# A change to a kernel

A Trainium2 kernel in Tile. Each change is traced through the code before it is run; then its result is given, and at the end why.

## The kernel

This version passes the check below.

~~~python
import itertools
from contextlib import ExitStack, nullcontext
import concourse.bass as bass
import concourse.tile as tile
from concourse import mybir
from concourse._compat import with_exitstack
from concourse.bass import ts
from concourse.masks import make_identity
FP = mybir.dt.float32
AF = mybir.ActivationFunctionType
ALU = mybir.AluOpType
AX = mybir.AxisListType
P = 128
LN_EPS = 1e-5
ATT_EPS = 1e-6
@with_exitstack
def block_kernel(
    ctx: ExitStack,
    tc: tile.TileContext,
    x: bass.AP,
    wq: bass.AP,
    wk: bass.AP,
    wv: bass.AP,
    wo: bass.AP,
    bq: bass.AP,
    bk: bass.AP,
    bv: bass.AP,
    bo: bass.AP,
    w_in: bass.AP,
    w1: bass.AP,
    w_out: bass.AP,
    w2: bass.AP,
    wg: bass.AP,
    we: bass.AP,
    gb: bass.AP,
    eb: bass.AP,
    out: bass.AP,
):
    nc = tc.nc
    B, S, D = x.shape
    G = wg.shape[1]
    E = we.shape[1]
    EG = E // G
    HID = w_out.shape[0]
    DH = 16
    KD = D // P
    KH = HID // P
    NT = S // P
    assert G == 2 and EG == 4 and D == 256 and S == 512
    PAIRS = [(g * EG + i, g * EG + i + d) for g in range(G) for d in range(1, EG) for i in range(EG - d)]
    NP = len(PAIRS)
    GP = NP // G
    TT = B * NT
    TILES = TT + NP - 1
    LINE = [0, 1, 2, 3, 0, 2, 1, 3]
    SPOT = [0, 1, 2, 4, 6, 3]
    NL = len(LINE)
    BASE = D + 2
    ROW = HID + BASE
    SURE, STEP = 67, 4
    AHEAD = 3
    TG = 8
    TR = 5
    assert TT % TG == 0
    const = ctx.enter_context(tc.tile_pool(name="const", bufs=1))
    wp = ctx.enter_context(tc.tile_pool(name="weights", bufs=1))
    keep = ctx.enter_context(tc.tile_pool(name="keep", bufs=1))
    work = ctx.enter_context(tc.tile_pool(name="work", bufs=2))
    one = ctx.enter_context(tc.tile_pool(name="one", bufs=1))
    small = ctx.enter_context(tc.tile_pool(name="small", bufs=2))
    dram = ctx.enter_context(tc.tile_pool(name="dram", bufs=1, space=bass.MemoryType.DRAM))
    ps_mm = ctx.enter_context(tc.tile_pool(name="ps_mm", bufs=6, space=bass.MemoryType.PSUM))
    ps_y = ctx.enter_context(tc.tile_pool(name="ps_y", bufs=2, space=bass.MemoryType.PSUM))
    h_d = dram.tile([TT * P, ROW], FP, name="h_d")
    xn_d = [dram.tile([S, D], FP, name=f"xn_d_{i}") for i in range(2)]
    q_d = [dram.tile([S, D], FP, name=f"q_d_{i}") for i in range(2)]
    out_rows = out.rearrange("b s d -> (b s) d")
    x_all, kk_all, qq_all, xn_all = (
        keep.tile([P, 2, NT, D], FP, name=f"{n}_all") for n in ("x", "kk", "qq", "xn")
    )
    hs_all = keep.tile([P, KH, S], FP, name="hs_all")
    def load_x(b, pieces=1):
        xt = x_all[:, b % 2]
        n = NT // pieces
        for i in range(pieces):
            nc.sync.dma_start(
                out=xt[:, ts(i, n), :], in_=x[b, ts(i, n * P), :].rearrange("(t p) d -> p t d", p=P)
            )
        return xt
    Q = 32
    NQ = P // Q
    def by_quadrant(a):
        return a.rearrange("p (q c i) -> p c q i", q=NQ, i=Q)
    eps_sb = const.tile([P, 1], FP)
    nc.gpsimd.memset(eps_sb, LN_EPS)
    ident = const.tile([P, P], FP)
    make_identity(nc, ident)
    root = const.tile([P, 1], FP)
    nc.scalar.activation(root, eps_sb, AF.Sqrt)
    xs = {0: load_x(0, NT)}
    KR = D + E + G
    wkr_sb = wp.tile([P, KD, KR], FP)
    nc.scalar.dma_start(out=wkr_sb[:, :, 0:D], in_=wk.rearrange("(p c) f -> p c f", p=P))
    nc.gpsimd.dma_start(out=wkr_sb[:, :, D : D + E], in_=we.rearrange("(p c) e -> p c e", p=P))
    nc.gpsimd.dma_start(out=wkr_sb[:, :, D + E : KR], in_=wg.rearrange("(p c) e -> p c e", p=P))
    wq_sb = wp.tile([P, KD, D], FP)
    nc.scalar.dma_start(out=wq_sb, in_=wq.rearrange("(p c) f -> p c f", p=P))
    bkr_sb = const.tile([P, KR], FP)
    nc.gpsimd.dma_start(out=bkr_sb[:, 0:D], in_=bk.partition_broadcast(P))
    nc.gpsimd.dma_start(out=bkr_sb[:, D : D + E], in_=eb.partition_broadcast(P))
    nc.gpsimd.dma_start(out=bkr_sb[:, D + E : KR], in_=gb.partition_broadcast(P))
    bq_sb = const.tile([P, D], FP)
    nc.gpsimd.dma_start(out=bq_sb, in_=bq.partition_broadcast(P))
    bv_sb = const.tile([P, KD], FP)
    for q in range(NQ):
        nc.gpsimd.dma_start(
            out=bv_sb[ts(q, Q)], in_=bv[ts(q, KD * Q)].rearrange("(c i) -> i c", i=Q)
        )
    bo_sb = const.tile([P, D], FP)
    nc.gpsimd.dma_start(out=bo_sb, in_=bo.partition_broadcast(P))
    if B > 1:
        xs[1] = load_x(1)
    w1_sb = wp.tile([P, KD, 2 * HID], FP)
    nc.sync.dma_start(out=w1_sb, in_=w1.rearrange("(p c) f -> p c f", p=P))
    win_sb = wp.tile([P, KD, 2 * HID], FP)
    nc.sync.dma_start(out=win_sb, in_=w_in.rearrange("(p c) f -> p c f", p=P))
    wv_sb = wp.tile([P, KD, D], FP)
    for k in range(KD):
        for c in range(KD):
            nc.sync.dma_start(
                out=wv_sb[:, k, ts(c, P)].rearrange("p (q i) -> p q i", i=Q), in_=by_quadrant(wv[ts(k, P), :])[:, c]
            )
    wo_sb = wp.tile([P, KD, D], FP)
    for q in range(NQ):
        nc.sync.dma_start(
            out=wo_sb[ts(q, Q)], in_=wo[ts(q, KD * Q), :].rearrange("(c i) d -> i c d", i=Q)
        )
    wout_sb = wp.tile([P, KH, D], FP)
    nc.sync.dma_start(out=wout_sb, in_=w_out.rearrange("(c p) d -> p c d", p=P))
    w2_sb = wp.tile([P, KH, G * NL * D], FP)
    def load_expert(i):
        W = HID // NQ
        for q in range(NQ):
            tc.keep_in_program_order(nc.sync.dma_start(
                out=w2_sb[ts(q, Q), :, ts(i, D)],
                in_=w2[ts(q, W), i // NL * EG + LINE[i % NL], :].rearrange("(c j) d -> j c d", j=Q),
            ))
    ones = const.tile([P, P], FP)
    nc.gpsimd.memset(ones, 1.0)
    headmask = const.tile([P, P], FP)
    nc.gpsimd.affine_select(
        out=headmask, in_=ones, pattern=[[-DH, P // DH], [0, DH]],
        compare_op=ALU.is_ge, fill=0.0, base=0, channel_multiplier=1,
    )
    nc.gpsimd.affine_select(
        out=headmask, in_=headmask, pattern=[[DH, P // DH], [0, DH]],
        compare_op=ALU.is_ge, fill=0.0, base=DH - 1, channel_multiplier=-1,
    )
    before = const.tile([P, P], FP)
    nc.gpsimd.affine_select(
        out=before, in_=ones, pattern=[[1, P]],
        compare_op=ALU.is_gt, fill=0.0, base=0, channel_multiplier=-1,
    )
    place = const.tile([P, NT * G, EG], FP)
    for j in range(EG):
        nc.gpsimd.memset(place[:, :, j : j + 1], float(j))
    BF = mybir.dt.bfloat16
    count = const.tile([P, P], BF)
    nc.gpsimd.iota(count, pattern=[[1, P]], base=0, channel_multiplier=0,
                   allow_small_or_imprecise_dtypes=True)
    number = const.tile([P, TT], BF)
    nc.gpsimd.iota(number, pattern=[[1, TT]], base=1, channel_multiplier=0,
                   allow_small_or_imprecise_dtypes=True)
    row = const.tile([P, 1], FP)
    nc.gpsimd.iota(row, pattern=[[0, 1]], base=0, channel_multiplier=1,
                   allow_small_or_imprecise_dtypes=True)
    first_slot = const.tile([P, TR], FP)
    nc.gpsimd.iota(first_slot, pattern=[[P, TR]], base=0, channel_multiplier=TR * P,
                   allow_small_or_imprecise_dtypes=True)
    steps = const.tile([P, NP], FP)
    spots = [(g * NL + i) * D for g in range(G) for i in SPOT]
    for c in range(NP):
        nc.gpsimd.memset(steps[:, c : c + 1], float(spots[c] - (spots[c - 1] if c else 0)))
    hot = keep.tile([P, TT, NP], BF)
    ahead_of = keep.tile([P, TT + 1, NP], BF)
    nc.gpsimd.memset(ahead_of[:, 0, :], 0.0)
    last_xn, last_copy = [], []
    def turn(to, rows, tag, b, parts):
        blocks = work.tile([P, S // Q, KD * Q], FP, tag="blocks", name=f"{tag}_{b}")
        for q in range(NQ):
            nc.sync.dma_start(
                out=blocks[ts(q, Q)],
                in_=rows[:, ts(q, KD * Q)].rearrange("(n j) m -> j n m", j=Q),
            )
        def place():
            return nc.vector.transpose(
                to.rearrange("p c (n j) -> p n c j", j=Q),
                blocks.rearrange(f"p n {parts} -> p n c i", i=Q),
            )
        return place
    def normalize(b):
        xt = xs[b]
        st = small.tile([P, NT, 6], FP, tag="st", name=f"st_{b}")
        mv = small.tile([P, NT, 2], FP, tag="mv", name=f"mv_{b}")
        sd = small.tile([P, NT], FP, tag="sd", name=f"sd_{b}")
        rs = small.tile([P, NT], FP, tag="rs", name=f"rs_{b}")
        xn = xn_all[:, b % 2]
        n = 1 if b == 0 else NT
        made = []
        for g in range(0, NT, n):
            with tc.issue_after(last_xn[-1].ins) if last_xn else nullcontext():
                for t in range(g, g + n):
                    nc.vector.bn_stats(out=st[:, t, :], in_=xt[:, t, :])
            for t in range(g, g + n):
                nc.vector.bn_aggr(out=mv[:, t, :], in_=st[:, t, :])
            with tc.issue_after(last_copy[-1].ins) if last_copy else nullcontext():
                nc.scalar.activation(sd[:, g : g + n], mv[:, g : g + n, 1], AF.Sqrt, bias=eps_sb)
            nc.vector.reciprocal(rs[:, g : g + n], sd[:, g : g + n])
            for t in range(g, g + n):
                made.append(nc.vector.tensor_scalar(
                    xn[:, t, :], xt[:, t, :], mv[:, t, 0:1], rs[:, t : t + 1],
                    ALU.subtract, ALU.mult,
                ))
        last_xn[:] = made[-1:]
        xnT = work.tile([P, KD, S], FP, tag="xnT", name=f"xnT_{b}")
        if b < 2:
            for t in range(NT):
                pt = ps_mm.tile([P, KD, P], FP, tag="mm", name=f"pt_{b}_{t}")
                for c in range(KD):
                    nc.tensor.transpose(
                        pt[:, c, :], xn[:, t, :].rearrange("p (m c) -> p c m", c=KD)[:, c], ident
                    )
                last_copy.append(nc.scalar.copy(xnT[:, :, ts(t, P)], pt))
            return xn, xnT, None
        last_copy.clear()
        nc.sync.dma_start(out=xn_d[b % 2].rearrange("(t p) d -> p t d", p=P), in_=xn)
        return xn, xnT, turn(xnT, xn_d[b % 2], "xb", b, "(i c)")
    def residual(b):
        res = work.tile([P, NT, BASE], FP, tag="res", name=f"res_{b}")
        nc.gpsimd.tensor_tensor(
            res[:, :, 0:D], xs.pop(b), bo_sb.unsqueeze(1).to_broadcast([P, NT, D]), ALU.add
        )
        return res
    def feature_map(b, y, tag):
        low = one.tile([P, NT, D], FP, tag="low", name=f"{tag}_{b}")
        nc.vector.tensor_scalar(low, y, 0.0, None, ALU.min)
        nc.scalar.activation(low, low, AF.Exp)
        nc.vector.scalar_tensor_tensor(y, y, 0.0, low, ALU.max, ALU.add)
    def project(b, xnT):
        kk = kk_all[:, b % 2]
        qq = qq_all[:, b % 2]
        lg = small.tile([P, NT, E + G], FP, tag="lg", name=f"lg_{b}")
        for t in range(NT):
            pk = ps_mm.tile([P, KR], FP, tag="mm", name=f"pk_{b}_{t}")
            for k in range(KD):
                nc.tensor.matmul(
                    pk, lhsT=xnT[:, k, ts(t, P)], rhs=wkr_sb[:, k, :],
                    start=(k == 0), stop=(k == KD - 1),
                )
            nc.vector.tensor_tensor(kk[:, t, :], pk[:, 0:D], bkr_sb[:, 0:D], ALU.add)
            nc.vector.tensor_tensor(lg[:, t, :], pk[:, D:KR], bkr_sb[:, D:KR], ALU.add)
        feature_map(b, kk, "km")
        for t2 in range(0, NT, 2):
            pq = ps_mm.tile([P, 2, D], FP, tag="mm", name=f"pq_{b}_{t2}")
            for t in (0, 1):
                for k in range(KD):
                    nc.tensor.matmul(
                        pq[:, t, :], lhsT=xnT[:, k, ts(t2 + t, P)], rhs=wq_sb[:, k, :],
                        start=(k == 0), stop=(k == KD - 1),
                    )
            nc.vector.tensor_tensor(
                qq[:, t2 : t2 + 2, :], pq, bq_sb.unsqueeze(1).to_broadcast([P, 2, D]), ALU.add
            )
        feature_map(b, qq, "qm")
        return qq, kk, lg
    def route(b, lg, res):
        def tl(n, tag):
            return small.tile([P, NT, n], FP, tag=tag, name=f"{tag}_{b}")
        def grouped(a):
            return a.rearrange("p t (g e) -> p t g e", g=G)
        def spread(a):
            return a.unsqueeze(3).to_broadcast([P, NT, G, EG])
        mx = tl(G + 1, "mx")
        nc.vector.tensor_reduce(mx[:, :, 0:G], grouped(lg[:, :, 0:E]), AX.X, ALU.max)
        nc.vector.tensor_reduce(mx[:, :, G : G + 1], lg[:, :, E : E + G], AX.X, ALU.max)
        ex = tl(E + G, "ex")
        nc.vector.tensor_tensor(
            grouped(ex[:, :, 0:E]), grouped(lg[:, :, 0:E]), spread(mx[:, :, 0:G]), ALU.subtract
        )
        nc.vector.tensor_tensor(
            ex[:, :, E : E + G], lg[:, :, E : E + G],
            mx[:, :, G : G + 1].to_broadcast([P, NT, G]), ALU.subtract,
        )
        nc.scalar.activation(ex, ex, AF.Exp)
        sm = tl(G + 1, "sm")
        nc.vector.tensor_reduce(sm[:, :, 0:G], grouped(ex[:, :, 0:E]), AX.X, ALU.add)
        nc.vector.tensor_reduce(sm[:, :, G : G + 1], ex[:, :, E : E + G], AX.X, ALU.add)
        nc.vector.reciprocal(sm, sm)
        gm = tl(G, "gm")
        e0, e1 = ex[:, :, E : E + 1], ex[:, :, E + 1 : E + 2]
        nc.vector.tensor_tensor(gm[:, :, 0:1], e0, e1, ALU.is_ge)
        nc.vector.tensor_tensor(gm[:, :, 1:2], e0, e1, ALU.is_lt)
        pe = tl(E, "pe")
        nc.vector.tensor_tensor(
            grouped(pe), grouped(ex[:, :, 0:E]), spread(sm[:, :, 0:G]), ALU.mult
        )
        pf = pe.rearrange("p t (g e) -> p (t g) e", g=G)
        wins = small.tile([P, NT * G, EG], FP, tag="wins", name=f"wins_{b}")
        beats = small.tile([P, NT * G, EG - 1], FP, tag="beats", name=f"beats_{b}")
        nc.gpsimd.tensor_copy(wins, place)
        for s in range(1, EG):
            n = EG - s
            nc.vector.tensor_tensor(beats[:, :, 0:n], pf[:, :, 0:n], pf[:, :, s:EG], ALU.is_ge)
            nc.vector.tensor_tensor(wins[:, :, 0:n], wins[:, :, 0:n], beats[:, :, 0:n], ALU.add)
            nc.vector.tensor_tensor(
                wins[:, :, s:EG], wins[:, :, s:EG], beats[:, :, 0:n], ALU.subtract
            )
        sel = small.tile([P, NT * G, EG], FP, tag="sel", name=f"sel_{b}")
        nc.vector.scalar_tensor_tensor(
            sel, wins, EG - 2.5, gm.rearrange("p t g -> p (t g)").unsqueeze(2).to_broadcast([P, NT * G, EG]),
            ALU.is_ge, ALU.mult,
        )
        nc.vector.tensor_tensor(
            pe, pe, sm[:, :, G : G + 1].to_broadcast([P, NT, E]), ALU.mult
        )
        mine = hot[:, ts(b, NT), :]
        marks = mine.rearrange("p t (g c) -> p (t g) c", g=G)
        parts = small.tile([P, 2, NT * G, GP], FP, tag="parts", name=f"parts_{b}")
        c = 0
        for d in range(1, EG):
            n = EG - d
            nc.vector.tensor_tensor(
                marks[:, :, c : c + n], sel[:, :, 0:n], sel[:, :, d:EG], ALU.mult
            )
            i, j = (0, 1) if d < EG - 1 else (1, 0)
            nc.vector.tensor_tensor(
                parts[:, i, :, c : c + n], marks[:, :, c : c + n], pf[:, :, 0:n], ALU.mult
            )
            nc.vector.tensor_tensor(
                parts[:, j, :, c : c + n], marks[:, :, c : c + n], pf[:, :, d:EG], ALU.mult
            )
            c += n
        for i in range(2):
            nc.vector.tensor_reduce(
                res[:, :, D + i : D + i + 1],
                parts[:, i].rearrange("p (t g) c -> p t (g c)", g=G), AX.X, ALU.add,
            )
        for t in range(b * NT, (b + 1) * NT):
            nc.gpsimd.tensor_tensor(ahead_of[:, t + 1, :], ahead_of[:, t, :], hot[:, t, :], ALU.add)
    def between(b, n):
        if b + 2 >= B:
            for _ in range(n or 0):
                next(steps_of_order)
    def hidden_rows(b, xnT, then):
        for t in range(NT):
            halves = []
            for half in range(2):
                ph = ps_mm.tile([P, HID], FP, tag="mm", name=f"phr_{b}_{t}_{half}")
                for k in range(KD):
                    nc.tensor.matmul(
                        ph, lhsT=xnT[:, k, ts(t, P)], rhs=w1_sb[:, k, ts(half, HID)],
                        start=(k == 0), stop=(k == KD - 1),
                    )
                halves.append(ph)
            sa = work.tile([P, HID], FP, tag="sa", name=f"sa_hr_{b}_{t}")
            nc.scalar.activation(sa, halves[0], AF.Silu)
            hr = work.tile([P, HID], FP, tag="hr", name=f"hr_{b}_{t}", bufs=3)
            nc.vector.tensor_tensor(hr, halves[1], sa, ALU.mult)
            nc.sync.dma_start(out=h_d[ts(b * NT + t, P), 0:HID], in_=hr)
            between(b, then(t))
    def hidden(b, xnT):
        h = hs_all
        made = []
        for f in range(KH):
            halves = []
            for half in range(2):
                ph = ps_mm.tile([P, S], FP, tag="mm", name=f"phs_{b}_{f}_{half}")
                for k in range(KD):
                    nc.tensor.matmul(
                        ph, lhsT=win_sb[:, k, ts(half * KH + f, P)], rhs=xnT[:, k, :],
                        start=(k == 0), stop=(k == KD - 1),
                    )
                halves.append(ph)
            sa = work.tile([P, S], FP, tag="sa", name=f"sa_hs_{b}_{f}")
            made.append((
                nc.scalar.activation(sa, halves[0], AF.Silu),
                nc.vector.tensor_tensor(h[:, f, :], halves[1], sa, ALU.mult),
            ))
        return h, made
    def key_sum(b, kk):
        k2 = one.tile([P, 2, D], FP, tag="k2", name=f"k2_{b}")
        nc.gpsimd.tensor_tensor(k2, kk[:, 0:2, :], kk[:, 2:4, :], ALU.add)
        nc.gpsimd.tensor_tensor(k2[:, 0, :], k2[:, 0, :], k2[:, 1, :], ALU.add)
        pks = ps_mm.tile([P, D], FP, tag="mm", name=f"pks_{b}")
        nc.tensor.matmul(pks, lhsT=ones, rhs=k2[:, 0, :], start=True, stop=True)
        ksb = work.tile([P, D], FP, tag="ksb", name=f"ksb_{b}")
        nc.vector.tensor_copy(ksb, pks)
        return ksb
    def summarize(b, xn, kk):
        pxk = ps_mm.tile([P, KD, D], FP, tag="mm", name=f"pxk_{b}")
        for c in range(KD):
            for t in range(NT):
                nc.tensor.matmul(
                    pxk[:, c, :], lhsT=xn[:, t, ts(c, P)], rhs=kk[:, t, :],
                    start=(t == 0), stop=(t == NT - 1),
                )
        xk = one.tile([P, KD, D], FP, tag="xk", name=f"xk_{b}")
        nc.scalar.copy(xk, pxk)
        return xk
    def mix(b, xk, ksb):
        pvk = ps_mm.tile([P, KD, P], FP, tag="mm", name=f"pvk_{b}")
        for c in range(KD):
            for k in range(KD):
                nc.tensor.matmul(
                    pvk[:, c, :], lhsT=wv_sb[:, k, ts(c, P)],
                    rhs=by_quadrant(xk[:, k, :])[:, c],
                    start=(k == 0), stop=(k == KD - 1),
                )
        vk = one.tile([P, KD, P], FP, tag="vk", name=f"vk_{b}")
        for c in range(KD):
            nc.vector.scalar_tensor_tensor(
                vk[:, c, :].rearrange("p (q i) -> p q i", i=Q), by_quadrant(ksb)[:, c],
                bv_sb[:, c : c + 1], pvk[:, c, :].rearrange("p (q i) -> p q i", i=Q),
                ALU.mult, ALU.add,
            )
        nc.vector.tensor_tensor(
            vk, vk, headmask.unsqueeze(1).to_broadcast([P, KD, P]), ALU.mult
        )
        pm = ps_mm.tile([P, KD, D], FP, tag="mm", name=f"pm_{b}")
        for c in range(KD):
            nc.tensor.matmul(
                pm[:, c, :], lhsT=vk[:, c, :], rhs=wo_sb[:, c, :], start=True, stop=True
            )
        kvo = one.tile([P, KD, D], FP, tag="kvo", name=f"kvo_{b}")
        nc.scalar.copy(kvo, pm)
        return kvo
    def attend(b, qq, ksb):
        H = D // DH
        qk = one.tile([P, NT, D], FP, tag="low", name=f"qk_{b}")
        nc.vector.tensor_tensor(qk, qq, ksb.unsqueeze(1).to_broadcast([P, NT, D]), ALU.mult)
        rz = small.tile([P, NT * H], FP, tag="rz", name=f"rz_{b}")
        nc.vector.tensor_reduce(
            rz, qk.rearrange("p t (h e) -> p (t h) e", e=DH), AX.X, ALU.add
        )
        nc.vector.tensor_scalar(rz, rz, ATT_EPS, None, ALU.max)
        nc.vector.reciprocal(rz, rz)
        nc.vector.tensor_tensor(
            qq.rearrange("p t (h e) -> p (t h) e", e=DH),
            qq.rearrange("p t (h e) -> p (t h) e", e=DH),
            rz.unsqueeze(2).to_broadcast([P, NT * H, DH]), ALU.mult,
        )
        nc.sync.dma_start(out=q_d[b % 2].rearrange("(t p) d -> p t d", p=P), in_=qq)
        qT = one.tile([P, KD, S], FP, tag="qT", name=f"qT_{b}")
        return qT, turn(qT, q_d[b % 2], "qb", b, "(c i)")
    def outputs(b, t, qT, kvo, hs):
        if b + 2 < B:
            po = ps_y.tile([P, D], FP, tag="py", name=f"po_{b}_{t}")
        else:
            po = ps_mm.tile([P, D], FP, tag="mm", name=f"po_{b}_{t}")
        parts = [(hs[:, f, ts(t, P)], wout_sb[:, f, :]) for f in range(KH)]
        parts += [(qT[:, c, ts(t, P)], kvo[:, c, :]) for c in range(KD)]
        for i, (a, w) in enumerate(parts):
            nc.tensor.matmul(po, lhsT=a, rhs=w, start=(i == 0), stop=(i == len(parts) - 1))
        return po
    def gather(b, res, qT, kvo, hs, placed, then):
        for t in range(NT):
            po = outputs(b, t, qT, kvo, hs)
            with tc.issue_after(placed.ins) if placed and t > 1 else nullcontext():
                nc.vector.tensor_tensor(res[:, t, 0:D], po, res[:, t, 0:D], ALU.add)
            nc.sync.dma_start(out=h_d[ts(b * NT + t, P), HID:ROW], in_=res[:, t, :])
            between(b, then(t))
    def order():
        I32, U32 = mybir.dt.int32, mybir.dt.uint32
        total = keep.tile([P, NP], FP)
        nc.vector.tensor_copy(total, ahead_of[:, TT, :])
        pc = ps_mm.tile([P, 2 * NP], FP, tag="mm", name="pc")
        tc.keep_in_program_order(
            nc.tensor.matmul(pc[:, 0:NP], lhsT=before, rhs=total, start=True, stop=True)
        )
        nc.tensor.matmul(pc[:, NP:], lhsT=ones, rhs=total, start=True, stop=True)
        pcs = keep.tile([P, 2 * NP], FP)
        nc.vector.tensor_copy(pcs, pc)
        ci = keep.tile([P, NP], I32)
        nc.vector.tensor_scalar(ci, pcs[:, NP:], float(P - 1), None, ALU.add)
        nc.vector.tensor_scalar(ci, ci, 7, 7, ALU.arith_shift_right, ALU.logical_shift_left)
        PAD = 8
        runs = [keep.tile([P, PAD + NP], FP, name=f"runs_{i}") for i in range(2)]
        for r in runs:
            nc.gpsimd.memset(r, 0.0)
        nc.vector.tensor_copy(runs[0][:, PAD:], ci)
        for i, d in enumerate((1, 2, 4, 8)):
            a, r = runs[i % 2], runs[(i + 1) % 2]
            nc.vector.tensor_tensor(r[:, PAD:], a[:, PAD:], a[:, PAD - d : PAD - d + NP], ALU.add)
        starts = runs[0][:, PAD - 1 : PAD - 1 + NP]
        off = keep.tile([P, NP], FP)
        nc.vector.tensor_tensor(off, pcs[:, 0:NP], starts, ALU.add)
        sl = one.tile([P, TT, NP], FP, tag="low", name="sl")
        nc.vector.tensor_tensor(
            sl, ahead_of[:, 0:TT, :], off.unsqueeze(1).to_broadcast([P, TT, NP]), ALU.add
        )
        nc.vector.tensor_tensor(sl, sl, hot, ALU.mult)
        slot = keep.tile([P, TT], I32)
        slf = keep.tile([P, TT], FP)
        nc.vector.tensor_reduce(slf, sl, AX.X, ALU.add)
        nc.vector.tensor_copy(slot, slf)
        part = keep.tile([P, 2, TT], I32)
        nc.vector.tensor_scalar(part[:, 0, :], slot, P - 1, None, ALU.bitwise_and)
        nc.vector.tensor_scalar(part[:, 1, :], slot, 7, None, ALU.arith_shift_right)
        place_of = keep.tile([P, 2, TT], BF)
        nc.vector.tensor_copy(place_of, part)
        at = keep.tile([P, TR, NP], FP)
        nc.vector.tensor_tensor(
            at, starts.unsqueeze(1).to_broadcast([P, TR, NP]),
            first_slot.unsqueeze(2).to_broadcast([P, TR, NP]), ALU.is_le,
        )
        nc.vector.tensor_tensor(
            at, steps.unsqueeze(1).to_broadcast([P, TR, NP]), at, ALU.mult
        )
        of = keep.tile([P, TR], FP)
        nc.vector.tensor_reduce(of, at, AX.X, ALU.add)
        where = keep.tile([P, TR], I32)
        nc.vector.tensor_copy(where, of)
        yield
        pi = ps_y.tile([P, 2 * TILES], FP, tag="py", name="pi")
        los = x_all.rearrange("p b t d -> p (b t d)").bitcast(BF).rearrange("p (n t j) -> p n t j", t=TG, j=P)
        his = [
            a[:, B % 2].rearrange("p t d -> p (t d)").bitcast(BF)[:, 0 : TG * 2 * TILES].rearrange(
                "p (t i n) -> p t i n", t=TG, i=2
            )
            for a in (qq_all, kk_all, xn_all)
        ]
        def marks(g):
            row_of, tile_of = (place_of[:, i, ts(g, TG)].unsqueeze(2) for i in range(2))
            lo, hi = los[:, g % 4], his[g % 3]
            nc.vector.tensor_tensor(
                lo, count.unsqueeze(1).to_broadcast([P, TG, P]), row_of.to_broadcast([P, TG, P]),
                ALU.is_equal,
            )
            at_tile = one.tile([P, TG, TILES], BF, tag="at_tile", name=f"at_tile_{g}")
            nc.vector.tensor_tensor(
                at_tile, count[:, 0:TILES].unsqueeze(1).to_broadcast([P, TG, TILES]),
                tile_of.to_broadcast([P, TG, TILES]), ALU.is_equal,
            )
            nc.vector.tensor_tensor(
                hi[:, :, 0, :], at_tile,
                number[:, ts(g, TG)].unsqueeze(2).to_broadcast([P, TG, TILES]), ALU.mult,
            )
            nc.vector.tensor_scalar(hi[:, :, 1, :], at_tile, row, None, ALU.mult)
        def add(g):
            for t in range(TG):
                tc.keep_in_program_order(nc.tensor.matmul(
                    pi, lhsT=los[:, g % 4, t, :], rhs=his[g % 3][:, t].rearrange("p i n -> p (i n)"),
                    start=(g + t == 0), stop=(g * TG + t == TT - 1),
                ))
        for g in range(TT // TG + 2):
            if g > 1:
                add(g - 2)
                yield
            if g < TT // TG:
                marks(g)
                yield
        pis = keep.tile([P, 2, TILES], FP)
        nc.vector.tensor_copy(pis.rearrange("p i n -> p (i n)"), pi)
        free = keep.tile([P, TILES], FP)
        nc.vector.tensor_scalar(free, pis[:, 0, :], 0.0, float(2 * TT * P), ALU.is_equal, ALU.mult)
        tok = keep.tile([P, TILES], FP)
        nc.vector.scalar_tensor_tensor(
            tok, pis[:, 0, :], float(P), pis[:, 1, :], ALU.mult, ALU.add
        )
        filled = keep.tile([1, 1], I32)
        nc.vector.tensor_scalar(
            filled, runs[0][0:1, PAD + NP - 1 : PAD + NP], 1.0 / P, None, ALU.mult
        )
        source = keep.tile([P, TILES], U32)
        nc.vector.tensor_scalar(source, tok, float(-P), 0.0, ALU.add, ALU.max)
        goal = keep.tile([P, TILES], U32)
        nc.vector.scalar_tensor_tensor(goal, tok, float(-P), free, ALU.add, ALU.add)
        yield source, goal, where, filled
    regs = []
    rows_of = [a.rearrange("p a b c -> p (a b c)") for a in (qq_all, x_all, kk_all, xn_all)]
    class Tiles:
        def __init__(self, tiles, source, goal, where):
            self.tiles, self.source, self.goal, self.where = tiles, source, goal, where
            self.n = len(tiles)
        def rows(self):
            hg = rows_of[self.tiles[0] // 2 % len(rows_of)][:, 0 : 2 * ROW]
            self.hg = hg.rearrange("p (n r) -> p n r", n=2)
            for j, i in enumerate(self.tiles):
                nc.gpsimd.indirect_dma_start(
                    out=self.hg[:, j], out_offset=None, in_=h_d,
                    in_offset=bass.IndirectOffsetOnAxis(ap=self.source[:, i : i + 1], axis=0),
                )
            return self
        def turn(self, after=(None, None)):
            n, W = self.n, HID // NQ
            behind = [(lambda i=i: tc.issue_after(i.ins)) if i else nullcontext for i in after]
            self.hT = work.tile([P, KH, 2 * P], FP, tag="xnT", name=f"hT_{self.tiles[0]}")
            to = self.hT.rearrange("p c (n a j) -> p n c a j", n=2, a=NQ)[:, 0:n]
            near = 1
            there = work.tile([P, NQ - near, 2, W], FP, tag="blocks", name=f"hb_{self.tiles[0]}")
            for a in range(near, NQ):
                for q in range(NQ):
                    with behind[0]():
                        nc.scalar.copy(
                            there[ts(q, Q), a - near, 0:n, :], self.hg[ts(a, Q), 0:n, ts(q, W)]
                        )
            for a in range(near):
                for q in range(NQ):
                    with behind[1]():
                        nc.vector.transpose(
                            to[ts(q, Q), :, :, a, :],
                            self.hg[ts(a, Q), 0:n, ts(q, W)].rearrange("p n (c i) -> p n c i", i=Q),
                        )
            for a in range(near, NQ):
                with behind[1]():
                    nc.vector.transpose(
                        to[:, :, :, a, :],
                        there[:, a - near, 0:n, :].rearrange("p n (c i) -> p n c i", i=Q),
                    )
            return self
        def sums(self):
            for j, i in enumerate(self.tiles):
                if i % TR == 0:
                    _, regs[:] = nc.values_load_multi_w_load_instructions(
                        self.where[i // TR : i // TR + 1, :], engines=[mybir.EngineType.PE],
                        min_val=0, max_val=(G * NL - 2) * D,
                        skip_runtime_bounds_check_because="a sum of steps up to one of the pairs, whatever the counts",
                    )
                py = ps_mm.tile([P, 2, D], FP, tag="mm", name=f"py_{i}")
                for f in range(KH):
                    nc.tensor.matmul(
                        py.rearrange("p j d -> p (j d)"), lhsT=self.hT[:, f, ts(j, P)],
                        rhs=w2_sb[:, f, bass.ds(regs[i % TR], 2 * D)],
                        start=(f == 0), stop=(f == KH - 1),
                    )
                base = self.hg[:, j, HID:ROW]
                y = work.tile([P, D], FP, tag="y", name=f"y_{i}", bufs=4)
                nc.vector.scalar_tensor_tensor(
                    y, py[:, 0, :], base[:, D : D + 1], base[:, 0:D], ALU.mult, ALU.add
                )
                nc.vector.scalar_tensor_tensor(
                    y, py[:, 1, :], base[:, D + 1 : D + 2], y, ALU.mult, ALU.add
                )
                stored = nc.gpsimd.indirect_dma_start(
                    out=out_rows,
                    out_offset=bass.IndirectOffsetOnAxis(ap=self.goal[:, i : i + 1], axis=0),
                    in_=y, in_offset=None, bounds_check=TT * P - 1, oob_is_err=False,
                )
                tc.declare_no_dep(stored.ins, group="out", reason="no two tiles write to the same row")
                tc.add_to_no_dep_group("out", stored.ins)
    def front(b, xnT):
        res = residual(b)
        qq, kk, lg = project(b, xnT)
        route(b, lg, res)
        return res, qq, kk
    waiting = list(range(G * NL))
    normed = {0: normalize(0)}
    fronts = {0: front(0, normed[0][1])}
    normed[1] = normalize(1)
    queries = {}
    xs[2] = load_x(2)
    for b in range(B):
        xn, xnT, _ = normed.pop(b)
        res, qq, kk = fronts.pop(b)
        if b + 1 < B:
            fronts[b + 1] = front(b + 1, normed[b + 1][1])
        if b + 2 == B:
            nc.sync.dma_start(
                out=h_d[ts(b + 1, S), HID:ROW].rearrange("(t p) h -> p t h", p=P), in_=fronts[b + 1][0]
            )
            steps_of_order = order()
        if b + 1 == B:
            hidden_rows(b, xnT, dict.fromkeys(range(NT), 2).get)
            *lists, filled = next(steps_of_order)
            tiles = [Tiles(list(range(i, min(i + 2, SURE))), *lists) for i in range(0, SURE, 2)]
        xk = summarize(b, xn, kk)
        if b == 0:
            sums = key_sum(0, kk)
            queries[0] = attend(0, qq, sums)
        if b + 2 < B:
            normed[b + 2] = normalize(b + 2)
        if b + 3 < B:
            xs[b + 3] = load_x(b + 3)
        if b + 1 < B:
            hidden_rows(b, xnT, {2: 1}.get)
        ksb, (qT, turned) = sums, queries.pop(b)
        turned()
        if b + 1 < B:
            sums = key_sum(b + 1, fronts[b + 1][2])
            queries[b + 1] = attend(b + 1, fronts[b + 1][1], sums)
        if b + 2 == B:
            next(steps_of_order)
        if b + 1 == B:
            for w in tiles[:AHEAD]:
                w.rows()
        hs, made = hidden(b, xnT)
        kvo = mix(b, xk, ksb)
        if b + 2 == B:
            next(steps_of_order)
        if b + 1 < B:
            gather(b, res, qT, kvo, hs, normed[b + 2][2]() if b + 2 < B else None, {0: 2, 1: 2, 3: 2}.get)
        for e in waiting[: 2 if b + 1 < B else G * NL]:
            load_expert(e)
        waiting = waiting[2:]
    n = nc.values_load(
        filled, min_val=TT, max_val=TILES,
        skip_runtime_bounds_check_because="whole tiles for all tokens, a part of a tile more for a pair",
    )
    for i, w in enumerate(tiles[: AHEAD - 1]):
        w.turn(made[2 * i + 1])
    for g, w in enumerate(tiles):
        if g + AHEAD < len(tiles):
            tiles[g + AHEAD].rows()
        if g + AHEAD - 1 < len(tiles):
            tiles[g + AHEAD - 1].turn()
        w.sums()
    def rest(i):
        if i < TILES:
            with tc.If(n > i):
                more = [
                    Tiles(list(range(j, min(j + 2, TILES))), *lists)
                    for j in range(i, min(i + STEP, TILES), 2)
                ]
                for w in more:
                    w.rows().turn()
                for w in more:
                    w.sums()
                rest(i + STEP)
    rest(SURE)
    for half, queue in enumerate((nc.sync, nc.scalar)):
        far = work.tile([P, 2, D], FP, tag="hr", name=f"far_{half}", bufs=3)
        queue.dma_start(
            out=far, in_=out[B - 1, ts(half, 2 * P), :].rearrange("(t p) d -> p t d", p=P)
        )
        for j in range(2):
            t = 2 * half + j
            po = outputs(B - 1, t, qT, kvo, hs)
            y = work.tile([P, D], FP, tag="y", name=f"last_{t}", bufs=4)
            nc.vector.tensor_tensor(y, po, far[:, j], ALU.add)
            (nc.sync, nc.scalar)[t % 2].dma_start(out=out[B - 1, ts(t, P), :], in_=y)
def kernel(**inputs):
    import numpy as np
    import concourse.bacc as bacc
    from concourse.bass_utils import run_bass_kernel_spmd
    attn = {k[len("L0_attn_"):]: np.asarray(v) for k, v in inputs.items() if k.startswith("L0_attn_")}
    ffn = {k[len("L0_ffn_"):]: np.asarray(v) for k, v in inputs.items() if k.startswith("L0_ffn_")}
    x = attn["inputs_q"]
    given = {
        "x": x,
        "wq": attn["Wq"], "wk": attn["Wk"], "wv": attn["Wv"], "wo": attn["Wo"],
        "bq": attn["bq"], "bk": attn["bk"], "bv": attn["bv"], "bo": attn["bo"],
        "w_in": ffn["w_in"].T, "w1": ffn["w1"].T, "w_out": ffn["w_out"].T,
        "w2": ffn["w2"].transpose(2, 0, 1),
        "wg": ffn["wg"].T, "we": ffn["we"].T, "gb": ffn["gb"], "eb": ffn["eb"],
    }
    nc = bacc.Bacc("TRN2", target_bir_lowering=False, num_devices=1)
    arrays, aps = {}, {}
    for name, a in given.items():
        a = np.ascontiguousarray(a)
        arrays[f"in_{name}"] = a
        aps[name] = nc.dram_tensor(
            f"in_{name}", a.shape, mybir.dt.from_np(a.dtype), kind="ExternalInput"
        ).ap()
    aps["out"] = nc.dram_tensor("out_0", x.shape, mybir.dt.from_np(x.dtype), kind="ExternalOutput").ap()
    with tile.TileContext(nc) as tc:
        block_kernel(tc, **aps)
    r = run_bass_kernel_spmd(nc, [arrays], core_ids=[0])
    return r.results[0]["out_0"]
~~~

## The check

Each version is built for the chip and then run in the instruction-level simulator with its race detector on. The run must end, and the outputs must be finite and agree with the reference within bounds. A version can fail by a data race, a semaphore race, a deadlock, NaN or inf, wrong values, a read of memory that it has not written, or a refusal by the build. The simulator fills memory that was never written with NaN and refuses most reads of bytes that still belong to an earlier tile. Tile gives a tile its slot at its first write; tiles of one tag take their slots in the order in which the code first writes them, while other ready work may be reordered; a deadlock over slots is found when the kernel is built.

## Change 1, to the kernel above

~~~diff
--- before.py
+++ after.py
@@ -460,7 +460,9 @@
         parts = [(hs[:, f, ts(t, P)], wout_sb[:, f, :]) for f in range(KH)]
         parts += [(qT[:, c, ts(t, P)], kvo[:, c, :]) for c in range(KD)]
         for i, (a, w) in enumerate(parts):
-            nc.tensor.matmul(po, lhsT=a, rhs=w, start=(i == 0), stop=(i == len(parts) - 1))
+            step = nc.tensor.matmul(po, lhsT=a, rhs=w, start=(i == 0), stop=(i == len(parts) - 1))
+            if b + 1 == B:
+                tc.keep_in_program_order(step)
         return po
     def gather(b, res, qT, kvo, hs, placed, then):
         for t in range(NT):
@@ -726,6 +728,7 @@
                 for w in more:
                     w.sums()
                 rest(i + STEP)
+    first_po = outputs(B - 1, 0, qT, kvo, hs)
     rest(SURE)
     for half, queue in enumerate((nc.sync, nc.scalar)):
         far = work.tile([P, 2, D], FP, tag="hr", name=f"far_{half}", bufs=3)
@@ -734,7 +737,7 @@
         )
         for j in range(2):
             t = 2 * half + j
-            po = outputs(B - 1, t, qT, kvo, hs)
+            po = outputs(B - 1, t, qT, kvo, hs) if t else first_po
             y = work.tile([P, D], FP, tag="y", name=f"last_{t}", bufs=4)
             nc.vector.tensor_tensor(y, po, far[:, j], ALU.add)
             (nc.sync, nc.scalar)[t % 2].dma_start(out=out[B - 1, ts(t, P), :], in_=y)
~~~

### Trace

1. Hunks. (a) `outputs`: each matmul into `po` is bound to `step` and, only when `b + 1 == B`, passed to `tc.keep_in_program_order`. (b) Before `rest(SURE)`: `first_po = outputs(B - 1, 0, qT, kvo, hs)`, one tile of pool `ps_mm`, tag "mm" (6 bufs), now live across the conditional blocks. (c) In the tail, `t == 0` uses `first_po`; t = 1, 2, 3 still call `outputs`.

2. Names. `qT`, `kvo`, `hs` are locals of the loop and after it hold the values for b = B-1. `turned()` has written `qT`, `mix` has returned `kvo`, and `hidden` has returned `hs_all`. All three were read after `rest(SURE)`; now one call reads them earlier. Is any written later, in between? `rest` writes "xnT" (`hT`), "blocks", "mm", "y", and the `qq_all`, `x_all`, `kk_all`, `xn_all` views through `rows`. None is `hs_all`, tag "qT" or "kvo". Each write that fills them precedes the new call in code, and Tile draws the read-after-write edges. Closed.

3. Accumulation of `first_po`. `parts` has KH entries for `hs`, then KD = 2 for `qT`. Index 0 has `start=True`, the last has `stop=True`. `po` is [128, 256] fp32 = 1024 bytes, within one 2 KiB bank. The Trainium skill's PSUM page states that a start matmul clears the written-bits over the whole bank and quadrants, so a second group in that bank would be a danger. PSUM tiles are padded to a bank, and pools hold 6 + 2 = 8 banks, so no `py` shares a live `first_po` bank. The chain is whole before the conditional begins. No clearing between its matmuls arises.

4. Slots. NP = 12, so TILES = TT + 11. B is not printed in the inputs; with B = 16, TT = 64 and TILES = 75. Then `rest(67)` makes tiles 67..70, `rest(71)` makes 71..74, and `rest(75)` returns. That is 8 `py` tiles in "mm" with `first_po` held. Can one wait on `first_po`, whose last reader is the `tensor_tensor` after the conditionals?

5. Five slots remain. `py_67` writes KH matmuls, is read by two `scalar_tensor_tensor`, and is released. Its readers need only `hg` and `y`; `y` has 4 bufs, released by the output scatter. First trip: py_67 takes any free slot among five. Middle: py_71 is the fifth. Last: py_72, py_73, py_74 need slots returned by earlier `py`, whose readers do not depend on `first_po`. Slots are allocated from a free pool, so a held slot is passed over. A strict rotation would give py_72 the slot of `first_po` and close a cycle; the described allocation is a pool of free slots, so that cycle is not shown. This remains the main doubt.

6. Before the conditional, py_66 and `first_po`: `first_po` comes after `py_66` in the code and takes its slot when one of the six is free. The preceding `py` tiles are drained by vector work that needs nothing from `first_po`. In the tail, po for t = 1, 2, 3 needs three more slots: at most four live beside drained `py` tiles. Closed.

7. `keep_in_program_order`. It is already applied to matmuls in `add` and to queue loads in `load_expert`. The new marked matmuls come after all of those in the code: `pc` and the `pi` groups are exhausted by the generator before `lists` is returned. Order along the code agrees with the data edges, so no backward edge appears. For b = B-2 the condition is false, so `gather` is unmarked. The helper's internals are not printed.

8. The conditional. `regs` is loaded for PE at i = 70, inside the block; the new matmuls use static addresses and touch no register. Instructions in an If cannot interleave with those outside, and `first_po` is written outside it, whether or not the branch is taken. Its read after the block therefore has written bytes.

9. Output dependency. `far` is still read from `out` after `rest(SURE)`, so the scatters from the conditionals remain before it in code. `declare_no_dep` concerns only the group of scatters, and neither side moved. For t = 0, `y` is `first_po + far[:, 0]`: half 0, j 0; the right columns. For t = 3: half 1, j 1, own `po`. The value `first_po` is a tile and `if t else first_po` selects it only at t = 0. Values agree.

10. Weighing. The riskiest new access is the read of `first_po` after eight more "mm" tiles. It is closed by allocation from free slots, with five slots that recycle without it. PE writes and the vector read are ordered by Tile's dependencies. A build-time slot deadlock is the remaining possibility, if the pool rotated strictly. The forecast is a pass.

Verdict before the run: it passes the check (chance of passing: 77 in 100).

### Result

The version deadlocked.

~~~text
DeadlockException: Deadlock detected!
Tile py_67_6740 (needed by I-6685, BassTileConditionalBlock from kernel.py::721) is waiting for a slot of tag 'mm' of pool 'ps_mm' (bufs=6); only 1 of that tag's slots is held (by po_15_0_6678), but this control-flow block can't start until as many are free as its body uses.
If the tiles on a line above must be live at the same time, raise bufs= for their tag or give some of them another tag.
  line 768, in kernel: with tile.TileContext(nc) as tc:
~~~

## Trying a fix

The message says that py_67, first written inside the conditional block, lacks a slot of tag 'mm' in 'ps_mm' (bufs=6). Only one slot is held, by po_15_0, and the block cannot start until as many are free as its body uses. The line `first_po = outputs(B - 1, 0, qT, kvo, hs)` before `rest(SURE)` creates that holder; with B = 16 it takes the `else` branch of `outputs`. Its only reader, the addition with `far[:, j]`, stands after the block. The body writes eight `py` tiles, 67 to 74, through six slots, so five free slots are not enough. Block and release wait for each other. The repair tried here holds the early tile outside 'mm'. Tag "py" of `ps_y` has two slots, the body uses none, and `pi`, its last user, is read by then. More `ps_mm` buffers would exceed eight banks.

~~~diff
--- before.py
+++ after.py
@@ -454,5 +454,5 @@
         return qT, turn(qT, q_d[b % 2], "qb", b, "(c i)")
     def outputs(b, t, qT, kvo, hs):
-        if b + 2 < B:
+        if b + 2 < B or (b + 1 == B and t == 0):
             po = ps_y.tile([P, D], FP, tag="py", name=f"po_{b}_{t}")
         else:
~~~

All six 'mm' slots can drain before the block, since po_15_0 now sits in 'ps_y'. That pool keeps its two banks, and after `pi` no other tile asks for tag "py", so the count closes. The accumulation, operands and reader are unchanged. The new risk is small; what remains is a second fault hidden behind the deadlock, such as the program-order marks on tail matmuls after the conditional block. A pass is likely. Chance of passing: 88 in 100.

The patched version passed the check.

The run confirms that the deadlock is gone and that the program-order marks hide no second fault in the check; the patched version was not run on a chip. The patch cures the fault and keeps the early `first_po`, giving up only one of the two `ps_y` slots while the blocks run. It does not prove the exact count the body claims, nor the need for the marks, which no run tested alone.

## Why change 1 failed

The rule that decides the case is in the message: a control-flow block starts only when as many slots of a tag are free as its body uses. The nested `rest(71)` stands inside the body of `rest(67)`. The four `py` tiles of the outer body alone would fit in the five free slots, so the refusal points to the nested four being counted too. The count is of slots, not tiles: with bufs=6 the eight tiles can use at most six, and the patched version, with all six able to be free, passed.

The held slot cannot be released first. Its reader, `nc.vector.tensor_tensor(y, po, far[:, j], ALU.add)`, stands after the block in the code and needs `far`, which is loaded from `out` after the scatters that the block makes.

Before the change every `outputs(B - 1, ...)` call followed `rest(SURE)`, so no such tile was held when the block started.

On a chip. The build stops while the instructions are being ordered, so no program exists and nothing reaches a chip.

The trace in hindsight. Step 5 went wrong. Step 4 had asked the right question, with the right count of eight tiles, but step 5 answered it with "Five slots remain", letting the tiles take and return slots one by one. It assumed without checking that slot allocation inside `with tc.If(n > i):` works as in straight-line code. Step 10 repeated this and tied the remaining doubt to strict rotation, which is not the cause.

The trace held the needed pieces. Step 8 used the rule that instructions in an If cannot interleave with those outside, but only to show that `first_po` is written. Step 9 noted that `far` is read from `out` after the block, without joining that to the release of `first_po`. Scheduling the block as one unit should have led to the test whether its whole demand on "mm" fits beside a tile that stays live across it.

To carry over. When a change keeps a tile that a Tile conditional block does not use live across that block, count the slots of that tag that the block uses as a whole, nested blocks included and never more than `bufs`, against the slots left free. Then check whether the held tile's last reader depends on the block.
